# A change to a kernel

A Trainium2 kernel in Tile. Each change is traced through the code before it is run; then its result is given, and at the end why.

## The inputs

From the reference program:

~~~python
kernel_name = 'mk_conv_preact_d2_conv_nhwc256_c4c22f'
~~~

The reference program's inputs, by name, type and shape:

~~~text
x: float32 [1, 128, 256, 256]
L0_conv_z: float32 [1, 256, 256, 128]
L0_conv_msa_mask: float32 [1, 128, 256]
L0_conv_ln_m_w: float32 [256]
L0_conv_ln_m_b: float32 [256]
L0_conv_ln_z_w: float32 [128]
L0_conv_ln_z_b: float32 [128]
L0_conv_Wq: float32 [256, 256]
L0_conv_Wk: float32 [256, 256]
L0_conv_Wv: float32 [256, 256]
L0_conv_Wb: float32 [8, 128]
L0_conv_Wg: float32 [256, 256]
L0_conv_bg: float32 [256]
L0_conv_Wo: float32 [256, 256]
L0_conv_bo: float32 [256]
L1_conv_w_in: float32 [768, 256]
L1_conv_b_in: float32 [768]
L1_conv_w_out: float32 [256, 256]
L1_conv_b_out: float32 [256]
~~~

## The kernel

This version passes the check below. Parts that the changes do not touch are left out, as marked.

~~~python
import math
from contextlib import ExitStack
import concourse.bass as bass
import concourse.tile as tile
from concourse import mybir
from concourse.masks import make_identity
from concourse._compat import with_exitstack
F32 = mybir.dt.float32
AF = mybir.ActivationFunctionType
ALU = mybir.AluOpType
AX = mybir.AxisListType
PSUM = bass.MemoryType.PSUM
DRAM = bass.MemoryType.DRAM
P = 128
NEG = -1e30
BIG = 3.0e38
def bcast(ap, axis, n):
    ap = ap.unsqueeze(axis)
    shape = list(ap.shape)
    shape[axis] = n
    return ap.broadcast_to(shape)
@with_exitstack
# ... lines 23 to 46 left out
):
    nc = tc.nc
    S, I, C = x.shape
    CZ = z.shape[2]
    H = wbT.shape[1]
    D0 = C // H
    H1, D1, BAND = 4, 64, 16
    G = 32
    GE = C // G
    NB = I // P
    KC = C // P
    NP = S // 2
    N2 = 2 * I
    assert (I, C, CZ, H, D0, NB, KC) == (256, 256, 128, 8, 32, 2, 2)
    QS = 1.0 / math.sqrt(D0)
    QS1 = 1.0 / math.sqrt(D1)
    const = ctx.enter_context(tc.tile_pool(name="const", bufs=1))
    dram = ctx.enter_context(tc.tile_pool(name="dram", bufs=1, space=DRAM))
    ident = const.tile([P, P], F32, name="ident")
    make_identity(nc, ident)
    ones = const.tile([P, P], F32, name="ones")
    nc.vector.memset(ones, 1.0)
    avg = const.tile([P, P], F32, name="avg")
    nc.vector.memset(avg, 1.0 / P)
    mhalf = const.tile([P, 64], F32, name="mhalf")
    nc.vector.memset(mhalf, -0.5)
    def load_chunks(src, n, name):
        t = const.tile([P, src.shape[0] // P, n], F32, name=name)
        nc.sync.dma_start(t, src.rearrange("(k p) n -> p k n", p=P))
        return t
    def load_col(src, name):
        t = const.tile([P, src.shape[0] // P], F32, name=name)
        nc.sync.dma_start(t, src.rearrange("(k p) -> p k", p=P))
        return t
    def load_row(src, name):
        n = src.shape[0]
        t = const.tile([P, n], F32, name=name)
        nc.sync.dma_start(t, src.unsqueeze(0).broadcast_to([P, n]))
        return t
    def gn_stats(src_tile, n, st, j):
        for g in range(G):
            nc.vector.bn_stats(st[:, g, j, :], src_tile[:, :, g * GE : (g + 1) * GE])
    def gn_merge(src_tile, n, run, j, pool):
# ... lines 90 to 92 left out
        st = pool.tile([P, G, 1, 6], F32, name="gst", tag="gst", bufs=2)
        d = pool.tile([P, G, 2], F32, name="gd", tag="gd", bufs=2)
        d2 = pool.tile([P, G, 2], F32, name="gd2", tag="gd2", bufs=2)
# ... lines 96 to 107 left out
    def gn_finish(st, nj, pool, psum, tag):
        mv = pool.tile([P, G, 2], F32, name=f"mv_{tag}", tag="gn_mv")
        for g in range(G):
            nc.vector.bn_aggr(mv[:, g, :], st[:, g, :, :].rearrange("p a b -> p (a b)"))
        mean_p = pool.tile([P, G], F32, name=f"mean_{tag}", tag="gn_a")
        nc.vector.tensor_copy(mean_p, mv[:, :, 0])
        ps = psum.tile([P, 512], F32, name=f"gps_{tag}", tag="mm")
        nc.tensor.matmul(ps[:, :G], avg, mean_p, start=True, stop=True)
        mu = pool.tile([P, G], F32, name=f"mu_{tag}", tag="gn_b")
        nc.vector.tensor_copy(mu, ps[:, :G])
        d = pool.tile([P, G], F32, name=f"d_{tag}", tag="gn_c")
# ... lines 119 to 121 left out
        ps2 = psum.tile([P, 512], F32, name=f"gps2_{tag}", tag="mm")
        nc.tensor.matmul(ps2[:, :G], avg, d, start=True, stop=True)
        rs = pool.tile([P, G], F32, name=f"rs_{tag}", tag="gn_d")
        nc.vector.tensor_scalar_add(rs, ps2[:, :G], 1e-5)
        nc.gpsimd.tensor_tensor(rs, rs, mhalf[:, :G], ALU.pow)
        M = const.tile([P, C], F32, name=f"M_{tag}")
        R = const.tile([P, C], F32, name=f"R_{tag}")
# ... lines 129 to 131 left out
    def gn_apply(dst, src, M, R):
        n = src.shape[1]
        nc.gpsimd.tensor_tensor(dst, src, bcast(M, 1, n), ALU.subtract)
        nc.gpsimd.tensor_tensor(dst, dst, bcast(R, 1, n), ALU.mult)
    def rows(ap, s0, n):
        return ap[s0 : s0 + n].rearrange("s (b p) c -> p (s b) c", p=P)
    GA = min(16, S)
    bias_sb = const.tile([P, NB, H, I], F32, name="bias_sb")
# ... lines 140 to 146 left out
    wb = const.tile([CZ, H], F32, name="wb")
# ... lines 148 to 157 left out
    mT = const.tile([P, NB, S], F32, name="mT")
    nc.sync.dma_start(mT, maskT.rearrange("(b p) s -> p b s", p=P))
    qb = const.tile([P, KC], F32, name="qb")
    kb = const.tile([P, KC], F32, name="kb")
    vb_r = const.tile([P, C], F32, name="vb_r")
    bz_r = const.tile([P, H], F32, name="bz_r")
    with tc.tile_pool(name="pre", bufs=2) as pre, tc.tile_pool(
        name="pre1", bufs=1
    ) as pre1, tc.tile_pool(name="pre_ps", bufs=2, space=PSUM) as pps:
        lnb_w = pre1.tile([P, KC, P], F32, name="lnb_w")
        for k in range(KC):
            nc.vector.tensor_scalar_mul(lnb_w[:, k, :], ones, lnb_c[:, k : k + 1])
        for w, dst in ((wq, qb), (wk, kb)):
            for m in range(KC):
                ps = pps.tile([P, 512], F32, name="b_ps", tag="mm")
# ... lines 173 to 179 left out
        ps = pps.tile([P, 512], F32, name="b_ps", tag="mm")
# ... lines 181 to 183 left out
        lzb_w = pre1.tile([P, P], F32, name="lzb_w")
        nc.vector.tensor_scalar_mul(lzb_w, ones, lzb_c)
        ps = pps.tile([P, 512], F32, name="b_ps", tag="mm")
# ... lines 187 to 198 left out
        st0 = pre1.tile([P, G, nga, 6], F32, name="st0")
        JB = 32
        zjobs = [(b, j) for b in range(NB) for j in range(0, I, JB)]
        def z_front(b, j0):
            zt = pre.tile([P, JB, CZ], F32, name="zt", tag="zt", bufs=3)
            nc.sync.dma_start(zt, z[b * P : (b + 1) * P, j0 : j0 + JB, :])
            st = pre.tile([P, JB, 6], F32, name="zst", tag="zst")
            for j in range(JB):
                nc.vector.bn_stats(st[:, j, :], zt[:, j, :])
            mu = pre.tile([P, JB], F32, name="zmu", tag="zmu")
            df = pre.tile([P, JB], F32, name="zdf", tag="zdf")
            var = pre.tile([P, JB], F32, name="zvar", tag="zvar")
# ... lines 211 to 218 left out
            rs = pre.tile([P, JB], F32, name="zrs", tag="zrs")
            nt = pre.tile([P, JB], F32, name="znt", tag="znt")
            nc.scalar.activation(rs, var, AF.Sqrt)
            nc.vector.reciprocal(rs, rs)
            nc.vector.tensor_mul(nt, rs, rs)
            nc.vector.tensor_mul(nt, nt, var)
# ... lines 225 to 227 left out
        def z_back(b, j0, zt, rs):
            ps_b = pps.tile([P, JB, H], F32, name="ps_b", tag="bias")
            def project(q, zT):
                for a in range(4):
                    nc.tensor.matmul(ps_b[:, q * 4 + a, :], zT[:, a, :], wb, start=True, stop=True)
            last = None
            for q in range(JB // 4):
                ps_t = pps.tile([P, 512], F32, name="ps_t", tag="zT", bufs=3)
                for a in range(4):
                    nc.tensor.transpose(ps_t[:, a * P : (a + 1) * P], zt[:, q * 4 + a, :], ident)
                zT = pre.tile([P, 4, P], F32, name="zT", tag="zT", bufs=3)
# ... lines 239 to 243 left out
            bt = pre.tile([P, JB, H], F32, name="bt", tag="bt")
# ... lines 245 to 250 left out
        for j in range(nga):
            xa = pre.tile([P, GA * NB, C], F32, name="xa", tag="xa")
# ... lines 253 to 261 left out
    GB = min(8, S)
    ngb = S // GB
    HS = 2
    x1 = [dram.tile([GB, I, C], F32, name=f"x1_{j}") for j in range(ngb)]
    st1 = const.tile([P, G, 1, 6], F32, name="st1")
    with tc.tile_pool(name="l0", bufs=2) as sb, tc.tile_pool(
        name="l0s", bufs=4
    ) as sm, tc.tile_pool(name="ps_mm", bufs=2, space=PSUM) as ps_mm, tc.tile_pool(
        name="ps_s", bufs=3, space=PSUM
    ) as ps_s, tc.tile_pool(name="ps_t", bufs=2, space=PSUM) as ps_t, tc.tile_pool(
        name="ps_o", bufs=1, space=PSUM
    ) as ps_o:
        def mm(name):
            return ps_mm.tile([P, 512], F32, name=name, tag="mm")
        def prep(p, d):
            s0 = 2 * p
            xt = sb.tile([P, 2 * NB, C], F32, name="xt", tag="xt")
            nc.sync.dma_start(xt, rows(x, s0, 2))
            mj = sb.tile([P, 2, I], F32, name="mj", tag="mj", bufs=1)
            nc.sync.dma_start(mj, mask[s0 : s0 + 2, :].unsqueeze(0).broadcast_to([P, 2, I]))
            xg = sb.tile([P, 2 * NB, C], F32, name="xg", tag="xg")
# ... lines 283 to 286 left out
            st = sm.tile([P, 2 * NB, 6], F32, name="lst", tag="lst")
            mv = sm.tile([P, 2 * NB, 2], F32, name="lmv", tag="lmv")
# ... lines 289 to 292 left out
            rs = sm.tile([P, 2 * NB], F32, name="lrs", tag="lrs")
# ... lines 294 to 296 left out
            xn = sb.tile([P, 2 * NB, C], F32, name="xn", tag="xn", bufs=1)
# ... lines 298 to 302 left out
            xgT = sb.tile([P, KC, N2], F32, name="xgT", tag="xgT", bufs=1)
            xnT = sb.tile([P, KC, N2], F32, name="xnT", tag="xnT")
# ... lines 305 to 311 left out
            qT = sb.tile([P, KC, N2], F32, name="qT", tag="qT")
            kT = sb.tile([P, KC, N2], F32, name="kT", tag="kT")
            gT = sb.tile([P, KC, N2], F32, name="gT", tag="gT")
# ... lines 315 to 328 left out
            v = sb.tile([P, 2, NB, C], F32, name="v", tag="v")
# ... lines 330 to 342 left out
            am = sb.tile([P, 2, NB, I], F32, name="am", tag="am")
# ... lines 344 to 351 left out
        def masked_bias(d, r, c):
            n = H // KC
            bm = sb.tile([P, NB, n, I], F32, name="bm", tag="bm")
            for b in range(NB):
                nc.gpsimd.tensor_tensor(
                    bm[:, b], bias_sb[:, b, c * n : (c + 1) * n, :], bcast(d["am"][:, r, b, :], 1, n), ALU.add
                )
            return bm
        def scores(d, r, hs, row):
            ps, es = {}, {}
            for h in hs:
                ps[h] = ps_s.tile([P, NB, I], F32, name="ps_sc", tag="s")
            for b in range(NB):
                for h in hs:
                    c, q = divmod(h, P // D0)
                    rs = slice(q * D0, (q + 1) * D0)
                    nc.tensor.matmul(
                        ps[h][:, b, :],
                        d["qT"][rs, c, r * I + b * P : r * I + (b + 1) * P],
                        d["kT"][rs, c, r * I : (r + 1) * I],
                        start=True, stop=True,
                    )
            for h in hs:
                q = h % (P // D0)
                t = sm.tile([P, NB, I], F32, name="t", tag="t", bufs=3)
                for b in range(NB):
                    nc.vector.tensor_tensor_reduce(
                        t[:, b, :], ps[h][:, b, :], row["bm"][:, b, q, :], -1.0, BIG, ALU.add, ALU.min,
                        row["nmx"][:, b, h : h + 1],
                    )
                es[h] = sm.tile([P, NB, I], F32, name="e", tag="e", bufs=3)
                for b in range(NB):
                    nc.scalar.activation(
                        es[h][:, b, :], t[:, b, :], AF.Exp, bias=row["nmx"][:, b, h : h + 1], scale=-1.0,
                        accum_out=row["sum"][:, b, h : h + 1],
                    )
            return es
        def values(h, e):
            ps = ps_t.tile([P, NB, I], F32, name="ps_pt", tag="t")
            for jc in range(NB):
                for b in range(NB):
                    nc.tensor.transpose(
                        ps[:, jc, b * P : (b + 1) * P], e[:, b, jc * P : (jc + 1) * P], ident
                    )
            eT = sm.tile([P, NB, I], F32, name="eT", tag="eT", bufs=4)
            if h % 2 == 0:
                nc.scalar.copy(eT, ps)
            else:
                nc.vector.tensor_copy(eT, ps)
            return eT
        def apply_values(d, r, h, row, eT):
            c, q = divmod(h, P // D0)
            for jc in range(NB):
                nc.tensor.matmul(
                    row["o"][q * D0 : (q + 1) * D0, c, :],
                    d["v"][:, r, jc, h * D0 : (h + 1) * D0],
                    eT[:, jc, :],
                    start=(jc == 0), stop=(jc == NB - 1),
                )
        def finish_row(d, r, row, xo):
            rc = sm.tile([P, NB, H], F32, name="rc", tag="rc")
            nc.vector.reciprocal(rc, row["sum"])
            re = sb.tile([P, NB, H, D0], F32, name="re", tag="re", bufs=1)
            for b in range(NB):
                nc.gpsimd.tensor_copy(re[:, b], bcast(rc[:, b, :], 2, D0))
            ps = mm("ps_r")
            rv = ps.rearrange("p (c i) -> p c i", c=KC)
            ref = re.rearrange("p b h d -> p b (h d)")
            for c in range(KC):
                for b in range(NB):
                    nc.tensor.transpose(
                        rv[:, c, b * P : (b + 1) * P], ref[:, b, c * P : (c + 1) * P], ident
                    )
            gr = sb.tile([P, KC, I], F32, name="gr", tag="gr", bufs=1)
            nc.vector.scalar_tensor_tensor(
                gr, d["gT"][:, :, r * I : (r + 1) * I], 1.0, rv, ALU.add, ALU.mult
            )
            oT = sb.tile([P, KC, I], F32, name="oT", tag="oT")
# ... lines 430 to 444 left out
        for p in range(NP):
# ... lines 446 to 450 left out
            def drain1():
                r_, h_, e_ = pend1.pop(0)
                pend2.append((r_, h_, values(h_, e_)))
            def drain2():
                r_, h_, eT_ = pend2.pop(0)
                if h_ == 0:
                    rws[r_]["o"] = ps_o.tile([P, KC, I], F32, name="ps_ov", tag="o")
                apply_values(d, r_, h_, rws[r_], eT_)
                if h_ == H - 1:
                    s = 2 * p + r_
                    finish_row(d, r_, rws[r_], xo[:, (s % GB) * NB : (s % GB + 1) * NB, :])
            if (2 * p) % GB == 0:
                xo = sb.tile([P, GB * NB, C], F32, name="xo", tag="xo")
            for r, h in work:
                if h == 0:
                    rws.append(
                        dict(
                            nmx=sm.tile([P, NB, H], F32, name="nmx", tag="nmx"),
                            sum=sm.tile([P, NB, H], F32, name="sum", tag="sum"),
# ... lines 470 to 493 left out
    W = P - BAND
    WM = I - 2 * W
    KM0, KM = W - BAND, WM + 2 * BAND
    bw = const.tile([W, 2, P], F32, name="bw")
    bmid = const.tile([WM, KM], F32, name="bmid")
    nc.gpsimd.memset(bw, 0.0)
    nc.gpsimd.memset(bmid, 0.0)
    def band(t, off, n):
        for sign in (1, -1):
            nc.gpsimd.affine_select(
                out=t, in_=t, compare_op=ALU.is_ge, fill=NEG,
                base=BAND + sign * off, pattern=[[sign, n]], channel_multiplier=-sign,
            )
# ... lines 507 to 509 left out
    with tc.tile_pool(name="l1", bufs=2) as sb, tc.tile_pool(
        name="l1s", bufs=4
    ) as sm, tc.tile_pool(name="ps1_mm", bufs=2, space=PSUM) as ps_mm, tc.tile_pool(
        name="ps1_s", bufs=3, space=PSUM
    ) as ps_s, tc.tile_pool(name="ps1_t", bufs=2, space=PSUM) as ps_t, tc.tile_pool(
        name="ps1_o", bufs=1, space=PSUM
    ) as ps_o:
        def mm1(name):
            return ps_mm.tile([P, 512], F32, name=name, tag="mm")
        def prep1(p, d):
            s0 = 2 * p
            xt = sb.tile([P, 2 * NB, C], F32, name="xt1", tag="xt", bufs=3)
            nc.sync.dma_start(xt, rows(x1[s0 // GB], s0 % GB, 2))
            xg = sb.tile([P, 2 * NB, C], F32, name="xg1", tag="xg")
# ... lines 524 to 527 left out
            xgT = sb.tile([P, KC, N2], F32, name="xgT1", tag="xgT")
# ... lines 529 to 534 left out
            qT = sb.tile([P, KC, N2], F32, name="qT1", tag="qT")
            kT = sb.tile([P, KC, N2], F32, name="kT1", tag="kT")
# ... lines 537 to 548 left out
            v = sb.tile([P, 2, NB, C], F32, name="v1", tag="v")
            vm = sb.tile([KM, 2, C], F32, name="vm1", tag="vm")
# ... lines 551 to 575 left out
        def scores1(d, r, c):
            e = sm.tile([W, 2, 2, P], F32, name="e1", tag="e", bufs=3)
            em = sm.tile([WM, 2, KM], F32, name="em1", tag="em", bufs=3)
            nmx = sm.tile([W, 2, 2], F32, name="nmx1", tag="nmx")
            nmm = sm.tile([WM, 2], F32, name="nmm1", tag="nmm")
            sm_w = sm.tile([W, 2, 2], F32, name="sum1", tag="sum")
            sm_m = sm.tile([WM, 2], F32, name="summ1", tag="summ")
            wins = ((0, W, 0, P, 0), (I - W, W, I - P, P, P), (W, WM, KM0, KM, 2 * P))
            pss = [ps_s.tile([P, 512], F32, name="ps_sc1", tag="s") for _ in range(2)]
# ... lines 585 to 593 left out
            for q, ps in enumerate(pss):
                t = sm.tile([W, 2, P], F32, name="t1", tag="t", bufs=3)
                tm = sm.tile([WM, KM], F32, name="tm1", tag="tm", bufs=3)
# ... lines 597 to 612 left out
            rw = sm.tile([W, 2, 2], F32, name="rw1", tag="rw")
            rm = sm.tile([WM, 2], F32, name="rm1", tag="rm")
            nc.vector.reciprocal(rw, sm_w)
            nc.vector.reciprocal(rm, sm_m)
            nc.gpsimd.tensor_tensor(
                e.rearrange("p q w j -> p (q w) j"), e.rearrange("p q w j -> p (q w) j"),
# ... lines 619 to 622 left out
        def values1(e, em):
            ps = ps_t.tile([P, 512], F32, name="ps_pt1", tag="t")
# ... lines 625 to 630 left out
            eT = sm.tile([P, 2, 2, W], F32, name="eT1", tag="eT", bufs=4)
            emT = sm.tile([KM, 2, WM], F32, name="emT1", tag="emT", bufs=4)
# ... lines 633 to 635 left out
        def apply1(d, r, c, o, eT, emT):
            for q in range(2):
                hs = slice((2 * c + q) * D1, (2 * c + q + 1) * D1)
                oq = o[q * D1 : (q + 1) * D1, c, :]
                for w in range(2):
                    q0 = 0 if w == 0 else I - W
                    nc.tensor.matmul(oq[:, q0 : q0 + W], d["v"][:, r, w, hs], eT[:, q, w, :], start=True, stop=True)
                nc.tensor.matmul(oq[:, W : W + WM], d["vm"][:, r, hs], emT[:, q, :], start=True, stop=True)
        def finish1(d, r, o, yo):
            oT = sb.tile([P, KC, I], F32, name="oT1", tag="oT")
# ... lines 646 to 660 left out
        for p in range(NP):
            nxt = {}
            ahead = prep1(p + 1, nxt) if p + 1 < NP else iter(())
            yo = sb.tile([P, 2 * NB, C], F32, name="yo", tag="yo")
            pend1, pend2, os = [], [], {}
            def step1():
                r_, c_, e_ = pend1.pop(0)
                pend2.append((r_, c_, values1(*e_)))
            def step2():
                r_, c_, eT_ = pend2.pop(0)
                if c_ == 0:
                    os[r_] = ps_o.tile([P, KC, I], F32, name="ps_o1", tag="o")
                apply1(d, r_, c_, os[r_], *eT_)
                if c_ == KC - 1:
                    finish1(d, r_, os[r_], yo)
# ... lines 676 to 718 left out
):
    nc = tc.nc
    S, I, C = x.shape
    CZ = z.shape[2]
    H = wbT.shape[1]
    D0 = C // H
    H1, D1, BAND = 4, 64, 16
    G = 32
    GE = C // G
    NB = I // P
    KC = C // P
    NP = S // 2
    N2 = 2 * I
    assert (I, C, CZ, H, D0, NB, KC) == (256, 256, 128, 8, 32, 2, 2)
    QS = 1.0 / math.sqrt(D0)
    QS1 = 1.0 / math.sqrt(D1)
    const = ctx.enter_context(tc.tile_pool(name="const", bufs=1))
    dram = ctx.enter_context(tc.tile_pool(name="dram", bufs=1, space=DRAM))
    ident = const.tile([P, P], F32, name="ident")
    make_identity(nc, ident)
    ones = const.tile([P, P], F32, name="ones")
    nc.vector.memset(ones, 1.0)
    avg = const.tile([P, P], F32, name="avg")
    nc.vector.memset(avg, 1.0 / P)
    mhalf = const.tile([P, 64], F32, name="mhalf")
    nc.vector.memset(mhalf, -0.5)
    def load_chunks(src, n, name):
        t = const.tile([P, src.shape[0] // P, n], F32, name=name)
        nc.sync.dma_start(t, src.rearrange("(k p) n -> p k n", p=P))
        return t
    def load_col(src, name):
        t = const.tile([P, src.shape[0] // P], F32, name=name)
        nc.sync.dma_start(t, src.rearrange("(k p) -> p k", p=P))
        return t
    def load_row(src, name):
        n = src.shape[0]
        t = const.tile([P, n], F32, name=name)
        nc.sync.dma_start(t, src.unsqueeze(0).broadcast_to([P, n]))
        return t
    def gn_stats(src_tile, n, st, j):
        for g in range(G):
            nc.vector.bn_stats(st[:, g, j, :], src_tile[:, :, g * GE : (g + 1) * GE])
    def gn_merge(src_tile, n, run, j, pool):
# ... lines 762 to 764 left out
        st = pool.tile([P, G, 1, 6], F32, name="gst", tag="gst", bufs=2)
        d = pool.tile([P, G, 2], F32, name="gd", tag="gd", bufs=2)
        d2 = pool.tile([P, G, 2], F32, name="gd2", tag="gd2", bufs=2)
# ... lines 768 to 779 left out
    def gn_finish(st, nj, pool, psum, tag):
        mv = pool.tile([P, G, 2], F32, name=f"mv_{tag}", tag="gn_mv")
        for g in range(G):
            nc.vector.bn_aggr(mv[:, g, :], st[:, g, :, :].rearrange("p a b -> p (a b)"))
        mean_p = pool.tile([P, G], F32, name=f"mean_{tag}", tag="gn_a")
        nc.vector.tensor_copy(mean_p, mv[:, :, 0])
        ps = psum.tile([P, 512], F32, name=f"gps_{tag}", tag="mm")
        nc.tensor.matmul(ps[:, :G], avg, mean_p, start=True, stop=True)
        mu = pool.tile([P, G], F32, name=f"mu_{tag}", tag="gn_b")
        nc.vector.tensor_copy(mu, ps[:, :G])
        d = pool.tile([P, G], F32, name=f"d_{tag}", tag="gn_c")
# ... lines 791 to 793 left out
        ps2 = psum.tile([P, 512], F32, name=f"gps2_{tag}", tag="mm")
        nc.tensor.matmul(ps2[:, :G], avg, d, start=True, stop=True)
        rs = pool.tile([P, G], F32, name=f"rs_{tag}", tag="gn_d")
        nc.vector.tensor_scalar_add(rs, ps2[:, :G], 1e-5)
        nc.gpsimd.tensor_tensor(rs, rs, mhalf[:, :G], ALU.pow)
        M = const.tile([P, C], F32, name=f"M_{tag}")
        R = const.tile([P, C], F32, name=f"R_{tag}")
# ... lines 801 to 803 left out
    def gn_apply(dst, src, M, R):
        n = src.shape[1]
        nc.gpsimd.tensor_tensor(dst, src, bcast(M, 1, n), ALU.subtract)
        nc.gpsimd.tensor_tensor(dst, dst, bcast(R, 1, n), ALU.mult)
    def rows(ap, s0, n):
        return ap[s0 : s0 + n].rearrange("s (b p) c -> p (s b) c", p=P)
    GA = min(16, S)
    eb = const.tile([P, H, NB, I], F32, name="eb")
# ... lines 812 to 817 left out
    w_out = const.tile([P, KC, C], F32, name="w_out")
# ... lines 819 to 822 left out
    wb = const.tile([CZ, H], F32, name="wb")
# ... lines 824 to 833 left out
    qb = const.tile([P, KC], F32, name="qb")
    kb = const.tile([P, KC], F32, name="kb")
    vb_r = const.tile([P, C], F32, name="vb_r")
    bz_r = const.tile([P, H], F32, name="bz_r")
    ok = const.tile([P, 4], F32, name="ok")
    nc.vector.memset(ok, 1.0)
    def check(src, lo, hi, col, pool):
        n, m = src.shape
        a = pool.tile([n, m], F32, name="chk", tag="chk", bufs=1)
        nc.vector.tensor_scalar(a, src, lo, None, ALU.is_gt)
        nc.vector.scalar_tensor_tensor(a, src, hi, a, ALU.is_lt, ALU.mult)
        nc.vector.tensor_reduce(ok[:n, col : col + 1], a, AX.X, ALU.min)
    def group_pairs(src, g):
        return src[:, :, g * GE : (g + 2) * GE].rearrange("p n (h e) -> p n e h", h=2)
    def finish_moments(run, n, pool, psum, tag):
        ps = psum.tile([P, 512], F32, name=f"gps_{tag}", tag="mm")
        mean_p = pool.tile([P, G], F32, name=f"mean_{tag}", tag="gn_a")
        nc.vector.tensor_copy(mean_p, run[:, :, 1])
        nc.tensor.matmul(ps[:, :G], avg, mean_p, start=True, stop=True)
        mu = pool.tile([P, G], F32, name=f"mu_{tag}", tag="gn_b")
        nc.vector.tensor_copy(mu, ps[:, :G])
        d = pool.tile([P, G], F32, name=f"d_{tag}", tag="gn_c")
# ... lines 856 to 858 left out
        ps2 = psum.tile([P, 512], F32, name=f"gps2_{tag}", tag="mm")
        nc.tensor.matmul(ps2[:, :G], avg, d, start=True, stop=True)
        rs = pool.tile([P, G], F32, name=f"rs_{tag}", tag="gn_d")
        nc.vector.tensor_scalar_add(rs, ps2[:, :G], 1e-5)
        nc.gpsimd.tensor_tensor(rs, rs, mhalf[:, :G], ALU.pow)
        M = const.tile([P, C], F32, name=f"M_{tag}")
        R = const.tile([P, C], F32, name=f"R_{tag}")
# ... lines 866 to 868 left out
    with tc.tile_pool(name="pre", bufs=2) as pre, tc.tile_pool(
        name="pre1", bufs=1
    ) as pre1, tc.tile_pool(name="pre_ps", bufs=2, space=PSUM) as pps:
        lnb_w = pre1.tile([P, KC, P], F32, name="lnb_w")
        for k in range(KC):
            nc.vector.tensor_scalar_mul(lnb_w[:, k, :], ones, lnb_c[:, k : k + 1])
        for w, dst in ((wq, qb), (wk, kb)):
            for m in range(KC):
                ps = pps.tile([P, 512], F32, name="b_ps", tag="mm")
# ... lines 878 to 884 left out
        ps = pps.tile([P, 512], F32, name="b_ps", tag="mm")
# ... lines 886 to 888 left out
        lzb_w = pre1.tile([P, P], F32, name="lzb_w")
        nc.vector.tensor_scalar_mul(lzb_w, ones, lzb_c)
        ps = pps.tile([P, 512], F32, name="b_ps", tag="mm")
# ... lines 892 to 902 left out
        ps = pps.tile([P, 512], F32, name="b_ps", tag="mm")
# ... lines 904 to 906 left out
        st0 = pre1.tile([P, nga, G, 3], F32, name="st0")
        IB, IS = 32, 64
        zjobs = [(b, i) for b in range(NB) for i in range(0, I, IB)]
        wbz = pre1.tile([P, 4, 4, H], F32, name="wbz")
# ... lines 911 to 913 left out
        def z_front(b, i0):
            nonlocal zrs
            zt = pre.tile([P, IB, CZ], F32, name="zt", tag="zt", bufs=3)
            nc.sync.dma_start(zt, z[i0 : i0 + IB, b * P : (b + 1) * P, :].rearrange("i p c -> p i c"))
            st = pre.tile([P, IB, 3], F32, name="zst", tag="zst")
# ... lines 919 to 924 left out
            if at == 0:
                zrs = pre.tile([P, IS], F32, name="zrs", tag="zrs", bufs=3)
# ... lines 927 to 930 left out
        def z_back(b, i0, zt, rs):
            nonlocal ps_b
            at = i0 % IS
            if at == 0:
                ps_b = pps.tile([P, 512], F32, name="ps_b", tag="bias", bufs=1)
            for j in range(at // 16, (at + IB) // 16):
                zTs = []
                for g in range(4):
                    ps_t = pps.tile([P, 512], F32, name="ps_t", tag="zT", bufs=3)
# ... lines 940 to 942 left out
                    zT = pre.tile([P, 512], F32, name="zT", tag="zT", bufs=10)
# ... lines 944 to 952 left out
            bT = pre.tile([P, 512], F32, name="bT", tag="bT")
            nc.scalar.copy(bT, ps_b)
            ps_k = pps.tile([P, 4, 4, 4, H], F32, name="ps_k", tag="keys", bufs=1)
# ... lines 956 to 959 left out
            bt = pre.tile([P, IS, H], F32, name="bt", tag="bt")
# ... lines 961 to 971 left out
        def x_block(j):
            xa = pre.tile([P, GA * NB, C], F32, name="xa", tag="xa")
            nc.sync.dma_start(xa, rows(x, j * GA, GA))
            for g in range(0, G, 2):
                nc.vector.bn_stats(st0[:, j, g : g + 2, :].rearrange("p g f -> p (g f)"), group_pairs(xa, g))
        def x_moments():
            each = GA * NB * GE
            run = pre1.tile([P, G, 3], F32, name="run0")
            d = pre1.tile([P, nga, G], F32, name="run0_d")
            nc.vector.tensor_reduce(run[:, :, 1], st0[:, :, :, 1].rearrange("p j g -> p g j"), AX.X, ALU.add)
            nc.vector.tensor_scalar_mul(run[:, :, 1], run[:, :, 1], 1.0 / nga)
            nc.vector.tensor_tensor(d, st0[:, :, :, 1], bcast(run[:, :, 1], 1, nga), ALU.subtract)
            nc.vector.scalar_tensor_tensor(d, d, float(each), d, ALU.mult, ALU.mult)
            nc.vector.tensor_tensor(d, d, st0[:, :, :, 2], ALU.add)
            nc.vector.tensor_reduce(run[:, :, 2], d.rearrange("p j g -> p g j"), AX.X, ALU.add)
            return finish_moments(run, nga * each, pre1, pps, "l0")
        behind, nx = None, 0
        for n, job in enumerate(zjobs):
            front = z_front(*job)
            if behind is not None:
                z_back(*behind)
            behind = (*job, *front)
            if nx < nga and nx * 12 <= n * nga:
                x_block(nx)
                nx += 1
                if nx == nga:
                    M0, R0 = x_moments()
        assert nx == nga
        z_back(*behind)
    GB = min(8, S)
    HQ = P // D0
    NT = 2 * NB
    x1 = [dram.tile([GB, I, C], F32, name=f"x1_{j}") for j in range(S // GB)]
    rsum = dram.tile([NP, HQ, 2, KC, I], F32, name="rsum")
    st1 = const.tile([P, G, 3], F32, name="st1")
    with tc.tile_pool(name="l0", bufs=2) as sb, tc.tile_pool(
        name="l0s", bufs=4
    ) as sm, tc.tile_pool(name="ps_mm", bufs=2, space=PSUM) as ps_mm, tc.tile_pool(
        name="ps_s", bufs=2, space=PSUM
    ) as ps_s, tc.tile_pool(name="ps_o", bufs=2, space=PSUM) as ps_o:
        def mm(name):
            return ps_mm.tile([P, 512], F32, name=name, tag="mm")
        class Pair:
            def __init__(self, p):
                self.p = p
                self.xt = sb.tile([P, NT, C], F32, name="xt", tag="xt", bufs=5)
                nc.sync.dma_start(self.xt, rows(x, 2 * p, 2))
            def centre(self):
                self.xg = sb.tile([P, NT, C], F32, name="xg", tag="xg", bufs=3)
                nc.gpsimd.tensor_tensor(self.xg, self.xt, bcast(M0, 1, NT), ALU.subtract)
            def scale(self):
                nc.gpsimd.tensor_tensor(self.xg, self.xg, bcast(R0, 1, NT), ALU.mult)
            def residual(self):
                nc.gpsimd.tensor_tensor(self.xt, self.xt, bcast(bo_r, 1, NT), ALU.add)
            def moments(self):
                st = sm.tile([P, NT, 6], F32, name="lst", tag="lst")
                self.mv = sm.tile([P, NT, 2], F32, name="lmv", tag="lmv")
                for t in range(NT):
                    nc.vector.bn_stats(st[:, t, :], self.xg[:, t, :])
                for t in range(NT):
                    nc.vector.bn_aggr(self.mv[:, t, :], st[:, t, :])
                self.rs = sm.tile([P, NT], F32, name="lrs", tag="lrs")
                nc.vector.tensor_scalar_add(self.rs, self.mv[:, :, 1], 1e-5)
            def root(self):
                nc.gpsimd.tensor_tensor(self.rs, self.rs, mhalf[:, :NT], ALU.pow)
            def norm(self, r):
                if r == 0:
                    self.xn = sb.tile([P, NT, C], F32, name="xn", tag="xn")
                for t in range(r * NB, (r + 1) * NB):
                    nc.vector.tensor_scalar(
                        self.xn[:, t, :], self.xg[:, t, :], self.mv[:, t, 0:1], self.rs[:, t : t + 1],
                        ALU.subtract, ALU.mult,
                    )
            def turn(self, src, name):
                dst = sb.tile([P, KC, N2], F32, name=name, tag=name)
                for k in range(KC):
                    ps = mm("ps_x")
                    for t in range(NT):
                        nc.tensor.transpose(ps[:, t * P : (t + 1) * P], src[:, t, k * P : (k + 1) * P], ident)
                    nc.scalar.copy(dst[:, k, :], ps)
                return dst
            def turn_g(self):
                self.xgT = self.turn(self.xg, "xgT")
            def turn_n(self):
                self.xnT = self.turn(self.xn, "xnT")
            def project(self, which, m):
                w, src, b, fn, sc = {
                    "gT": (wg, "xgT", bg_c, AF.Tanh, 0.5),
                    "qT": (wq, "xnT", qb, AF.Identity, 1.0),
                    "kT": (wk, "xnT", kb, AF.Identity, 1.0),
                }[which]
                if m == 0:
                    setattr(self, which, sb.tile([P, KC, N2], F32, name=which, tag=which, bufs=3 if which == "gT" else 2))
                ps = mm("ps_p")
                for k in range(KC):
                    nc.tensor.matmul(
                        ps, w[:, k, m * P : (m + 1) * P], getattr(self, src)[:, k, :],
                        start=(k == 0), stop=(k == KC - 1),
                    )
                nc.scalar.activation(
                    getattr(self, which)[:, m, :], ps, fn, bias=b[:, m : m + 1], scale=sc
                )
            def values(self, r):
                if r == 0:
                    self.v = sb.tile([P, 2, NB, C], F32, name="v", tag="v")
                self.ps_v = mm("ps_v")
                for b in range(NB):
                    t = r * NB + b
                    for k in range(KC):
                        nc.tensor.matmul(
                            self.ps_v[:, b * C : (b + 1) * C], self.xnT[:, k, t * P : (t + 1) * P], wv[:, k, :],
                            start=(k == 0), stop=(k == KC - 1),
                        )
            def keep_values(self, r):
                nc.vector.tensor_tensor(
                    self.v[:, r, :, :], self.ps_v.rearrange("p (b c) -> p b c", b=NB),
                    bcast(vb_r, 1, NB), ALU.add,
                )
            def scores(self, r, c):
                self.pss = [ps_s.tile([P, 2, NB, I], F32, name="ps_sc", tag="s") for _ in range(2)]
                for b in range(NB):
                    for q in range(HQ):
                        rs = slice(q * D0, (q + 1) * D0)
                        nc.tensor.matmul(
                            self.pss[q // 2][:, q % 2, b, :],
                            self.kT[rs, c, r * I + b * P : r * I + (b + 1) * P],
                            self.qT[rs, c, r * I : (r + 1) * I],
                            start=True, stop=True,
                        )
                self.es = []
                for a in range(2):
                    e = sm.tile([P, 2, NB, I], F32, name="e", tag=f"e{a}", bufs=2)
                    nc.scalar.activation(e, self.pss[a], AF.Exp)
                    self.es.append(e)
                return self.es
            def add_bias(self, r, c, es):
                for a in range(2):
                    h = c * HQ + 2 * a
                    eng = nc.vector if a == 0 else nc.gpsimd
                    eng.tensor_tensor(es[a], es[a], eb[:, h : h + 2], ALU.mult)
            def apply(self, r, c, es):
                o = ps_o.tile([P, 2, I], F32, name="ps_ov", tag="o")
                for what in range(2):
                    for b in range(NB):
                        for q in range(HQ):
                            h = c * HQ + q
                            w = self.v[:, r, b, h * D0 : (h + 1) * D0] if what == 0 else ones[:, :D0]
                            nc.tensor.matmul(
                                o[q * D0 : (q + 1) * D0, what, :], w, es[q // 2][:, q % 2, b, :],
                                start=(b == 0), stop=(b == NB - 1),
                            )
                self.o = o
            def gate(self, r, c):
                if (r, c) == (0, 0):
                    self.rv = sb.tile([P, 2, KC, I], F32, name="rv", tag="rv")
                if c == 0:
                    self.oT = sb.tile([P, KC, I], F32, name="oT", tag="oT")
                o = self.o
                nc.vector.reciprocal(self.rv[:, r, c, :], o[:, 1, :])
                gr = sm.tile([P, I], F32, name="gr", tag="gr", bufs=2)
                nc.vector.scalar_tensor_tensor(
                    gr, self.gT[:, c, r * I : (r + 1) * I], 1.0, self.rv[:, r, c, :], ALU.add, ALU.mult
                )
                nc.vector.tensor_tensor(self.oT[:, c, :], o[:, 0, :], gr, ALU.mult)
                if (r, c) == (1, KC - 1):
                    nc.sync.dma_start(
                        rsum[self.p].rearrange("q r c i -> q (r c i)"),
                        self.rv[0:P:D0].rearrange("q r c i -> q (r c i)"),
                    )
            def out_row(self, r):
                nonlocal xo
                s = 2 * self.p + r
                if s % GB == 0:
                    xo = sb.tile([P, GB * NB, C], F32, name="xo", tag="xo")
                self.ps_y = mm("ps_y")
                for b in range(NB):
                    for k in range(KC):
                        nc.tensor.matmul(
                            self.ps_y[:, b * C : (b + 1) * C], self.oT[:, k, b * P : (b + 1) * P], wo[:, k, :],
                            start=(k == 0), stop=(k == KC - 1),
                        )
            def keep_row(self, r):
                s = 2 * self.p + r
                nc.vector.tensor_tensor(
                    xo[:, (s % GB) * NB : (s % GB + 1) * NB, :], self.ps_y.rearrange("p (b c) -> p b c", b=NB),
                    self.xt[:, r * NB : (r + 1) * NB, :], ALU.add,
                )
                if (s + 1) % GB == 0:
                    j = s // GB
                    nc.sync.dma_start(x1[j].rearrange("s (b p) c -> p (s b) c", p=P), xo)
                    moments_of(xo, j)
        xo = None
        later = []
        def moments_of(src, j):
            new = st1 if j == 0 else sm.tile([P, G, 3], F32, name="gst", tag="gst", bufs=2)
            for g in range(0, G, 2):
                later.append(lambda g=g: nc.vector.bn_stats(
                    new[:, g : g + 2, :].rearrange("p g f -> p (g f)"), group_pairs(src, g)))
            if j == 0:
                return
            d = sm.tile([P, G], F32, name="gd", tag="gd", bufs=2)
            d2 = sm.tile([P, G], F32, name="gd2", tag="gd2", bufs=2)
            each = float(GB * NB * GE)
            def merge():
                nc.vector.tensor_sub(d, new[:, :, 1], st1[:, :, 1])
                nc.vector.scalar_tensor_tensor(d2, d, each * j / (j + 1), d, ALU.mult, ALU.mult)
                nc.vector.tensor_add(d2, d2, new[:, :, 2])
                nc.vector.tensor_add(st1[:, :, 2], st1[:, :, 2], d2)
                nc.vector.scalar_tensor_tensor(
                    st1[:, :, 1], d, 1.0 / (j + 1), st1[:, :, 1], ALU.mult, ALU.add
                )
            later.append(merge)
        def some(n):
            for _ in range(min(n, len(later))):
                later.pop(0)()
        def nothing(*_):
            pass
        class Nobody:
            def __getattr__(self, name):
                return nothing
        def pair(p):
            return Pair(p) if p < NP else Nobody()
        now, nxt, nn = pair(0), pair(1), pair(2)
        for d in (now, nxt):
            d.centre()
            d.scale()
            d.residual()
            d.moments()
            d.root()
            for r in range(2):
                d.norm(r)
        now.turn_g()
        now.turn_n()
        for which in ("gT", "qT", "kT"):
            for m in range(KC):
                now.project(which, m)
        for r in range(2):
            now.values(r)
            now.keep_values(r)
        with tc.manual_schedule():
            was, es = Nobody(), None
            for p in range(NP):
                nn3 = pair(p + 3)
                e = now.scores(0, 0)
                nn.centre()
                now.add_bias(0, 0, e)
                was.apply(1, 1, es)
                was.gate(1, 1)
                nxt.turn_g()
                nxt.project("gT", 0)
                nxt.project("gT", 1)
                some(2)
                es = e
                e = now.scores(0, 1)
                nn.scale()
                now.add_bias(0, 1, e)
                now.apply(0, 0, es)
                was.out_row(1)
                was.keep_row(1)
                now.gate(0, 0)
                nxt.turn_n()
                nxt.project("qT", 0)
                some(1)
                es = e
                e = now.scores(1, 0)
                now.add_bias(1, 0, e)
                nn.moments()
                nn.root()
                now.apply(0, 1, es)
                now.gate(0, 1)
                nxt.values(0)
                nxt.keep_values(0)
                nxt.project("kT", 0)
                nxt.values(1)
                nxt.keep_values(1)
                es = e
                e = now.scores(1, 1)
                nn.residual()
                now.add_bias(1, 1, e)
                now.apply(1, 0, es)
                now.out_row(0)
                now.gate(1, 0)
                now.keep_row(0)
                nn.norm(0)
                nn.norm(1)
                nxt.project("kT", 1)
                nxt.project("qT", 1)
                some(2)
                es = e
                was, now, nxt, nn = now, nxt, nn, nn3
            was.apply(1, 1, es)
            was.gate(1, 1)
            was.out_row(1)
            was.keep_row(1)
            some(len(later))
        M1, R1 = finish_moments(st1, S * NB * GE, sb, ps_mm, "l1")
    W = P + BAND
    bw = const.tile([P, NB, W], F32, name="bw")
    nc.gpsimd.memset(bw, 1.0)
    for b in range(NB):
        off = b * (I - W) - b * P
        for sign in (1, -1):
            nc.gpsimd.affine_select(
                out=bw[:, b, :], in_=bw[:, b, :], compare_op=ALU.is_ge, fill=0.0,
                base=BAND + sign * off, pattern=[[sign, W]], channel_multiplier=-sign,
            )
    DH = P // H1
    rsum1 = dram.tile([NP, H1, 2, I], F32, name="rsum1")
    with tc.tile_pool(name="l1", bufs=2) as sb, tc.tile_pool(
        name="l1s", bufs=4
    ) as sm, tc.tile_pool(name="ps1_mm", bufs=2, space=PSUM) as ps_mm, tc.tile_pool(
        name="ps1_s", bufs=2, space=PSUM
    ) as ps_s, tc.tile_pool(name="ps1_o", bufs=1, space=PSUM) as ps_o:
        def mm1(name):
            return ps_mm.tile([P, 512], F32, name=name, tag="mm")
        nM1 = const.tile([P, KC], F32, name="nM1")
        R1c = const.tile([P, KC], F32, name="R1c")
        for k in range(KC):
            ps = mm1("ps_mr")
            for n, src in enumerate((M1, R1)):
                nc.tensor.transpose(ps[:, n * P : (n + 1) * P], src[:, k * P : (k + 1) * P], ident)
            nc.vector.tensor_scalar_mul(nM1[:, k : k + 1], ps[:, 0:1], -1.0)
            nc.vector.tensor_copy(R1c[:, k : k + 1], ps[:, P : P + 1])
            nc.vector.tensor_scalar_mul(w_in[:, k, :], w_in[:, k, :], R1c[:, k : k + 1])
        def prep1(p, d):
            s0 = 2 * p
            xt = sb.tile([P, 2 * NB, C], F32, name="xt1", tag="xt", bufs=3)
            nc.sync.dma_start(xt, rows(x1[s0 // GB], s0 % GB, 2))
            xb = sb.tile([P, 2 * NB, C], F32, name="xb1", tag="xb", bufs=3)
            nc.gpsimd.tensor_tensor(xb, xt, bcast(bout_r, 1, 2 * NB), ALU.add)
            d["xb"] = xb
            xgT = sb.tile([P, KC, N2], F32, name="xgT1", tag="xgT")
            for k in range(KC):
                ps = mm1("ps_x1")
                for t in range(2 * NB):
                    nc.tensor.transpose(ps[:, t * P : (t + 1) * P], xt[:, t, k * P : (k + 1) * P], ident)
                nc.scalar.activation(xgT[:, k, :], ps, AF.Identity, bias=nM1[:, k : k + 1])
            yield
            qT = sb.tile([P, KC, N2], F32, name="qT1", tag="qT")
            kT = sb.tile([P, KC, N2], F32, name="kT1", tag="kT")
            for n, dst in ((0, qT), (1, kT)):
                for m in range(KC):
                    ps = mm1("ps_p1")
                    for k in range(KC):
                        nc.tensor.matmul(
                            ps, w_in[:, k, n * C + m * P : n * C + (m + 1) * P], xgT[:, k, :],
                            start=(k == 0), stop=(k == KC - 1),
                        )
                    nc.scalar.activation(
                        dst[:, m, :], ps, AF.Identity, bias=bin_c[:, n * KC + m : n * KC + m + 1]
                    )
                    yield
            v = sb.tile([P, 2, NB, C], F32, name="v1", tag="v")
            for r in range(2):
                ps = mm1("ps_v1")
                for b in range(NB):
                    t = r * NB + b
                    for k in range(KC):
                        nc.tensor.matmul(
                            ps[:, b * C : (b + 1) * C], xgT[:, k, t * P : (t + 1) * P], w_in[:, k, 2 * C : 3 * C],
                            start=(k == 0), stop=(k == KC - 1),
                        )
                nc.vector.tensor_tensor(
                    v[:, r, :, :], ps.rearrange("p (b c) -> p b c", b=NB), bcast(bv1_r, 1, NB), ALU.add
                )
                yield
            d.update(qT=qT, kT=kT, v=v)
        def q0(b):
            return b * (I - W)
        def scores1(d, r):
            es = []
            for c in range(KC):
                ps = ps_s.tile([P, 2, 512], F32, name="ps_sc1", tag="s")
                for b in range(NB):
                    for q in range(2):
                        rs = slice(q * D1, (q + 1) * D1)
                        nc.tensor.matmul(
                            ps[:, q, b * W : (b + 1) * W],
                            d["kT"][rs, c, r * I + b * P : r * I + (b + 1) * P],
                            d["qT"][rs, c, r * I + q0(b) : r * I + q0(b) + W],
                            start=True, stop=True,
                        )
                e = sm.tile([P, 2, NB * W], F32, name="e1", tag=f"e{c}", bufs=3)
                nc.scalar.activation(e, ps[:, :, : NB * W], AF.Exp)
                nc.gpsimd.tensor_tensor(e, e, bcast(bw.rearrange("p b w -> p (b w)"), 1, 2), ALU.mult)
                es.append(e)
            return es
        def apply1(d, r, es):
            o = ps_o.tile([P, 2, I], F32, name="ps_o1", tag="o")
            su = ps_o.tile([P, I], F32, name="ps_su1", tag="su")
            for a in range(3):
                for b in range(NB):
                    for h in range(H1):
                        at = slice(h * DH, (h + 1) * DH)
                        to = o[at, a, q0(b) : q0(b) + W] if a < 2 else su[at, q0(b) : q0(b) + W]
                        w = d["v"][:, r, b, h * D1 + a * DH : h * D1 + (a + 1) * DH] if a < 2 else ones[:, :DH]
                        nc.tensor.matmul(
                            to, w, es[h // 2][:, h % 2, b * W : (b + 1) * W],
                            start=(b == 0), stop=(b == NB - 1), skip_group_check=True,
                        )
            rv = d["rv"]
            nc.vector.reciprocal(rv[:, r, :], su)
            oT = sb.tile([P, 2, I], F32, name="oT1", tag="oT", bufs=3)
            nc.vector.tensor_tensor(oT, o, bcast(rv[:, r, :], 1, 2), ALU.mult)
            return oT
        def finish1(d, r, oT, yo):
            ps = mm1("ps_y1")
            for b in range(NB):
                for k in range(KC):
                    nc.tensor.matmul(
                        ps[:, b * C : (b + 1) * C], oT[:, k, b * P : (b + 1) * P], w_out[:, k, :],
                        start=(k == 0), stop=(k == KC - 1),
                    )
            nc.vector.tensor_tensor(
                yo[:, r * NB : (r + 1) * NB, :], ps.rearrange("p (b c) -> p b c", b=NB),
                d["xb"][:, r * NB : (r + 1) * NB, :], ALU.add,
            )
        todo1, ends1 = [], []
        def back1():
            d_, r_, es_ = todo1.pop(0)
            ends1.append((d_, r_, apply1(d_, r_, es_)))
        def end_row1():
            d_, r_, oT_ = ends1.pop(0)
            if r_ == 0:
                d_["yo"] = sb.tile([P, 2 * NB, C], F32, name="yo", tag="yo")
            finish1(d_, r_, oT_, d_["yo"])
            if r_ == 1:
                p_ = d_["p"]
                nc.sync.dma_start(rows(out, 2 * p_, 2), d_["yo"])
                nc.sync.dma_start(
                    rsum1[p_].rearrange("q r i -> q (r i)"), d_["rv"][0:P:DH].rearrange("q r i -> q (r i)")
                )
        d = {}
        for _ in prep1(0, d):
            pass
        for p in range(NP):
            nxt = {}
            ahead = prep1(p + 1, nxt) if p + 1 < NP else iter(())
            d.update(p=p, rv=sb.tile([P, 2, I], F32, name="rv1", tag="rv", bufs=3))
# ... lines 1411 to 1428 left out
    with tc.tile_pool(name="chk", bufs=1) as ck, tc.tile_pool(name="chk_ps", bufs=1, space=PSUM) as cps:
        check(eb.rearrange("p h b i -> p (h b i)"), math.exp(-20.0), math.exp(20.0), 0, ck)
        for j, src in enumerate((rsum.rearrange("n q r c i -> (n q r c i)"), rsum1.rearrange("n q r i -> (n q r i)"))):
            t = ck.tile([P, src.shape[0] // P], F32, name=f"rs_all{j}")
            nc.sync.dma_start(t, src.rearrange("(a b) -> a b", a=P))
            check(t, 1e-16, 1e8, 1 + j, ck)
        t = ck.tile([S, I], F32, name="mask_all")
        nc.sync.dma_start(t, mask)
        check(t, 1e-15, 1e15, 3, ck)
        tot = ck.tile([P, 1], F32, name="okmin")
        nc.vector.tensor_reduce(tot, ok, AX.X, ALU.min)
        ps = cps.tile([P, 512], F32, name="ok_ps")
# ... lines 1441 to 1443 left out
def mixer_kernel(ctx, tc, *args):
    nc = tc.nc
    keep = ctx.enter_context(tc.tile_pool(name="verdict", bufs=1))
    verdict = keep.tile([1, 1], mybir.dt.int32, name="verdict")
    fast_kernel(tc, *args, verdict)
    again = nc.values_load(verdict[0:1, 0:1], min_val=0, max_val=1)
    with tc.If(again > 0):
        general_kernel(tc, *args)
def kernel(**inputs):
# ... lines 1453 to 1457 left out
    def laid(name, *how):
        a = _np.asarray(inputs[name])
        if how:
            a = how[0](a)
        return _np.ascontiguousarray(a)
# ... lines 1463 to 1489 left out
    for name, a in given:
        arrays[f"in_{name}_dram"] = a
        args.append(
            nc.dram_tensor(f"in_{name}_dram", a.shape, _mybir.dt.from_np(a.dtype), kind="ExternalInput").ap()
        )
    args.append(nc.dram_tensor("out_0_dram", x_shape[1:], _mybir.dt.float32, kind="ExternalOutput").ap())
# ... lines 1496 to 1500 left out
~~~

## The check

Each version is built for the chip and then run in the instruction-level simulator with its race detector on. The run must end, and the outputs must be finite and agree with the reference within bounds. A version can fail by a data race, a semaphore race, a deadlock, NaN or inf, wrong values, a read of memory that it has not written, or a refusal by the build. The simulator fills memory that was never written with NaN and refuses most reads of bytes that still belong to an earlier tile. Tile gives a tile its slot at its first write; tiles of one tag take their slots in the order in which the code first writes them, while other ready work may be reordered; a deadlock over slots is found when the kernel is built.

## Change 1, to the kernel above

~~~diff
--- before.py
+++ after.py
@@ -1121,13 +1121,14 @@
                                 start=(b == 0), stop=(b == NB - 1),
                             )
                 self.o = o
-            def gate(self, r, c):
+            def invert(self, r, c):
                 if (r, c) == (0, 0):
                     self.rv = sb.tile([P, 2, KC, I], F32, name="rv", tag="rv")
+                nc.vector.reciprocal(self.rv[:, r, c, :], self.o[:, 1, :])
+            def gate(self, r, c):
+                o = self.o
                 if c == 0:
                     self.oT = sb.tile([P, KC, I], F32, name="oT", tag="oT")
-                o = self.o
-                nc.vector.reciprocal(self.rv[:, r, c, :], o[:, 1, :])
                 gr = sm.tile([P, I], F32, name="gr", tag="gr", bufs=2)
                 nc.vector.scalar_tensor_tensor(
                     gr, self.gT[:, c, r * I : (r + 1) * I], 1.0, self.rv[:, r, c, :], ALU.add, ALU.mult
@@ -1216,6 +1217,7 @@
                 nn.centre()
                 now.add_bias(0, 0, e)
                 was.apply(1, 1, es)
+                was.invert(1, 1)
                 was.gate(1, 1)
                 nxt.turn_g()
                 nxt.project("gT", 0)
@@ -1226,6 +1228,7 @@
                 nn.scale()
                 now.add_bias(0, 1, e)
                 now.apply(0, 0, es)
+                now.invert(0, 0)
                 was.out_row(1)
                 was.keep_row(1)
                 now.gate(0, 0)
@@ -1235,23 +1238,25 @@
                 es = e
                 e = now.scores(1, 0)
                 now.add_bias(1, 0, e)
-                nn.moments()
-                nn.root()
+                nn.residual()
                 now.apply(0, 1, es)
+                now.invert(0, 1)
                 now.gate(0, 1)
                 nxt.values(0)
                 nxt.keep_values(0)
+                nn.moments()
+                nn.root()
                 nxt.project("kT", 0)
                 nxt.values(1)
                 nxt.keep_values(1)
                 es = e
                 e = now.scores(1, 1)
-                nn.residual()
                 now.add_bias(1, 1, e)
                 now.apply(1, 0, es)
+                now.invert(1, 0)
                 now.out_row(0)
+                now.keep_row(0)
                 now.gate(1, 0)
-                now.keep_row(0)
                 nn.norm(0)
                 nn.norm(1)
                 nxt.project("kT", 1)
@@ -1260,6 +1265,7 @@
                 es = e
                 was, now, nxt, nn = now, nxt, nn, nn3
             was.apply(1, 1, es)
+            was.invert(1, 1)
             was.gate(1, 1)
             was.out_row(1)
             was.keep_row(1)
~~~

### Trace

1. Diff, in order.
- `gate` is split: the new `invert(r, c)` takes tag "rv" (sb, 2 slots) and writes `self.rv[:, r, c, :]` from `self.o[:, 1, :]` in PSUM tag "o". `gate` keeps "oT", "gr", the two multiplies and the DMA to `rsum`.
- `was.invert(1, 1)` goes before `was.gate(1, 1)`.
- `now.invert(0, 0)` goes before `was.out_row(1)`.
- `nn.residual()` moves up to follow `add_bias(1, 0, e)` (tag "xt"). `now.invert(0, 1)` is added. `nn.moments()` and `nn.root()` move down past `nxt.keep_values(0)` (tags "lst", "lmv", "lrs").
- `now.invert(1, 0)` is added; `now.keep_row(0)` moves before `now.gate(1, 0)` (tags "mm", "xo").
- The tail gains `was.invert(1, 1)`.

2. Does every `gate` have its `invert` first, on the same object? The calls pair up as (0,0), (0,1), (1,0) on `now`, then (1,1) on `was` one trip later or in the tail. `self.rv` is created at (0,0), before any use. At p=0 `was` is `Nobody`, whose `__getattr__` returns `nothing`, so `was.invert(1, 1)` does nothing. At the last trip `nxt` and `nn` are `Nobody`; `invert` is never called on them. All names resolve.

3. Could `self.o` change between `invert` and `gate`? It is set only in `apply`, as an attribute of the pair. For (0,0) the calls between are `was.out_row(1)` and `was.keep_row(1)`; for (1,0), `out_row(0)` and `keep_row(0)`. None calls `apply`. Both readers therefore see the same bank.

4. Tag "o" has 2 slots of 2*256*4 = 2048 bytes, one bank each. In order the tiles are (1,1) of the old pair, then (0,0), (0,1), (1,0). The third needs the first released, and that one's last reader, `was.gate(1, 1)`, precedes even `apply(0,0)`. `out_row` writes an "mm" bank, not the "o" bank that DVE still has to read, so delaying `gate` exposes no shared bank. The reciprocal follows the `what == 1` matmuls that end `apply`; it has one PSUM input and an SBUF output, which VectorE permits.

5. Does allocating "rv" earlier block its slot? Pair p's first write is `invert(0, 0)`. It reuses the slot of pair p-2, whose DMA is issued by `was.gate(1, 1)` at the head of trip p-1. Trip 0 and trip 1 take fresh slots; trip 2 waits for pair 0's DMA from trip 1. That DMA depends only on earlier work. All four regions are written before the DMA: (1,1) by the `invert` immediately preceding its `gate`.

6. Tag "oT": `gate(0, 0)` still follows `was.out_row(1)`. `gate(1, 0)` takes the slot of the old pair's row 1, read by that same `was.out_row(1)` earlier in the trip. `out_row(0)` reads row 0's tile, completed by `gate(0, 1)`. The new row's tile cannot replace `self.oT` too soon, because `out_row(0)` is called before `gate(1, 0)`.

7. `keep_row(0)` reads `ps_y` from the immediately preceding `out_row(0)` and `self.xt`. With s = 2p even and GB even, `(s + 1) % GB == 0` never holds here when GB is 8, so no store or `moments_of` moves. For "mm", the earlier read releases the bank sooner.

8. Is `residual` too early? It overwrites `xt` in place, and `centre` needs the raw `xt`. `nn.centre()` is at the top of the trip, and both are GpSimd instructions with a tracked write-after-read. `scale` and `moments` use `xg`, not `xt`. `keep_row` for that pair comes two trips later. In the prologue, pairs 0 and 1 already received theirs; pair 2 gets it in trip 0, once each.

9. `moments` reads `xg` after `scale`, writes `mv` and `rs`; `root` updates `rs`; `norm(0)` reads both later. That chain holds. Can GpSimd and DVE wait in a ring? GpSimd's `root` waits for DVE `moments`, which sits behind `keep_values(0)`, which waits for PE `values(0)`. PE before that point needs `apply(0, 1)` with the GpSimd product of `add_bias(0, 1)`, already earlier. `add_bias(1, 1)` comes after `root` and is needed only by `apply(1, 1)` next trip. Every wait points backwards in the written order, so no ring forms.

10. Slots for "xt" (5) and "xg" (3) keep their first-write order; "lst", "lmv" and "lrs" have 4 each and still one tile per trip. No tile is larger or added, so space stays unchanged.

11. Weighing: the riskiest new access is the delayed `gate(1, 0)` reading `o` and `rv` after `keep_row(0)`. It is closed by `self.o = o` being set only in `apply` and by the "o" tag's two slots. The arithmetic is unchanged; the forecast is a pass.

Verdict before the run: it passes the check (chance of passing: 95 in 100).

### Result

The version passed the check. It also gave the right result on a Trainium2 chip.

## Why change 1 passed

A near version read memory that it had not written, or went out of bounds:

~~~text
RuntimeError: Attempt to read data for sbuf tensor oT_2198 (id: 281) accessed memory that's potentially conflicting with
  - xa_1347 (line 973, id: 173)
~~~

From that version to this one:

~~~diff
--- before.py
+++ after.py
@@ -1125,9 +1125,9 @@
                 if (r, c) == (0, 0):
                     self.rv = sb.tile([P, 2, KC, I], F32, name="rv", tag="rv")
-                if c == 0:
-                    self.oT = sb.tile([P, KC, I], F32, name="oT", tag="oT")
                 nc.vector.reciprocal(self.rv[:, r, c, :], self.o[:, 1, :])
             def gate(self, r, c):
                 o = self.o
+                if c == 0:
+                    self.oT = sb.tile([P, KC, I], F32, name="oT", tag="oT")
                 gr = sm.tile([P, I], F32, name="gr", tag="gr", bufs=2)
                 nc.vector.scalar_tensor_tensor(
~~~

The change could most easily have broken the rebinding of `self.oT`. `now.out_row(0)` multiplies from `self.oT`, which must still be row 0's tile, written by `gate(0, 0)` and `gate(0, 1)`. In the new order `now.invert(1, 0)` comes before `now.out_row(0)`, and `now.gate(1, 0)` comes after it. `invert` writes only `self.rv`. The line `self.oT = sb.tile([P, KC, I], F32, name="oT", tag="oT")` stays under `if c == 0` in `gate`, so row 1's tile replaces the attribute only after row 0 has been read.

The near version put that allocation in `invert`. There `now.invert(1, 0)` pointed `self.oT` at a fresh tile that nothing had written, and `out_row(0)` read it. The message fits: an `oT` tile is read over bytes that still count as `xa`'s, a tile of the closed "pre" pool. Likely this is the first trip, when the second of the two "oT" slots has never been written; the message names the tile but not the trip. `was.out_row(1)` was safe even there, since `was` is another object with its own attribute. The deciding rule, from the code and the message, is that a read goes to whichever tile the attribute names at the call.

The trace in hindsight. The forecast was right. Step 6 decided it: it notes that `out_row(0)` reads row 0's tile, completed by `gate(0, 1)`, and that the new tile cannot replace `self.oT` because `out_row(0)` is called before `gate(1, 0)`. The near version broke exactly that order. Recounting agrees: two "oT" slots, two "o" slots of 2048 bytes each, and pair p's "rv" waiting for pair p-2's DMA issued in trip p-1. Step 11 ranked the delayed read of `o` as the riskiest access, though the near run shows the `oT` binding was the one a small edit breaks. The result settles the doubts about the moved `residual` and about a waiting ring in step 9.

To carry over. When a method is split and one half is called earlier, check for each attribute it rebinds whether a call now standing between the halves still needs the old tile; keep the allocation in the half that comes after that reader.
